# A change to a kernel

A Trainium2 kernel in raw Bass. Each change is traced through the code before it is run; then its result is given, and at the end why.

## The inputs

From the reference program:

~~~python
kernel_name = 'mk_adj_preln_d2_adj_256_968a5a'
_drawn_inputs = setup_inputs
def setup_inputs(seed: int = 0):
    np.random.seed(seed)
    _w = jnp.asarray
    def _rec_inputs():
        import jax
        import jax.numpy as jnp
        _gk = jax.random.key(seed)
        x = -0.0002928 + 1 * jax.random.normal(jax.random.fold_in(_gk, 1), (8, 2048, 256), jnp.float32)
        _w = (1.0 + jnp.arange(2048, dtype=jnp.float32)) ** -0.5
        _w = _w / _w.mean()
        _pij = jnp.clip(0.00195312 * _w[:, None] * _w[None, :], 0.0, 1.0)
        _a = jax.random.uniform(jax.random.fold_in(_gk, 2), (8, 2048, 2048)) < _pij
        adj = _a.astype(jnp.int32)
        return x, adj
    x, adj = _rec_inputs()
    def _L0_gnn_setup():
        import jax, jax.numpy as jnp
        import numpy as np
        NEG_INF = -1000000000.0
        SLOPE = 0.2
        key = jax.random.key(seed)
        k1, k2, k3, k4 = jax.random.split(key, 4)
        B, N, Fin, Fout = (16, 1024, 256, 256)
        h = jax.random.normal(k1, (B, N, Fin), dtype=jnp.float32)
        adj = jax.random.randint(k2, (B, N, N), 0, 2, dtype=jnp.int32)
        W = jax.random.normal(k3, (Fin, Fout), dtype=jnp.float32) * (1.0 / np.sqrt(Fin))
        a = jax.random.normal(k4, (2 * Fout,), dtype=jnp.float32) * (1.0 / np.sqrt(2 * Fout))
        return {'h': h, 'adj': adj, 'W': W, 'a': a}
    _L0_gnn_all = _L0_gnn_setup()
    _L0_gnn_in = {k: v for k, v in _L0_gnn_all.items() if k in ('W', 'a', )}
    del _L0_gnn_all
    def _L1_gnn_setup():
        import jax, jax.numpy as jnp
        import numpy as np
        IN_F = 256
        OUT_F = 256
        ALPHA = 0.2
        def _xavier(key, shape, gain=1.414):
            fan_in, fan_out = (shape[0], shape[1])
            limit = gain * np.sqrt(6.0 / (fan_in + fan_out))
            return jax.random.uniform(key, shape, jnp.float32, -limit, limit)
        key = jax.random.key(seed)
        k1, k2, k3, k4 = jax.random.split(key, 4)
        B, N = (8, 2048)
        h = jax.random.normal(k1, (B, N, IN_F), jnp.float32)
        adj = jax.random.randint(k2, (B, N, N), 0, 2, jnp.int32)
        W = _xavier(k3, (IN_F, OUT_F))
        a = _xavier(k4, (2 * OUT_F, 1))
        return {'h': h, 'adj': adj, 'W': W, 'a': a}
    _L1_gnn_all = _L1_gnn_setup()
    _L1_gnn_in = {k: v for k, v in _L1_gnn_all.items() if k in ('W', 'a', )}
    del _L1_gnn_all
    return {
        "x": x,
        "adj": adj,
        "L0_gnn_W": _L0_gnn_in["W"],
        "L0_gnn_a": _L0_gnn_in["a"],
        "L1_gnn_W": _L1_gnn_in["W"],
        "L1_gnn_a": _L1_gnn_in["a"],
    }
def setup_inputs(seed=0):
    import zlib
    import numpy as np
    out = dict(_drawn_inputs(seed))
    spreads = {}
    factors = {}
    for name, (base, spread) in spreads.items():
        noise = np.random.default_rng([zlib.crc32(name.encode()), seed]).standard_normal(out[name].shape)
        drawn = base * np.exp(spread * noise) if base else spread * noise
        out[name] = jnp.asarray(drawn.astype(out[name].dtype))
    for name, factor in factors.items():
        out[name] = (out[name] * factor).astype(out[name].dtype)
    return out
~~~

## The kernel

This version passes the check below. Parts that the changes do not touch are left out, as marked.

~~~python
from contextlib import ExitStack
import concourse.bass as bass
from concourse import mybir
from concourse.alu_op_type import AluOpType as ALU
F32 = mybir.dt.float32
F32R = mybir.dt.float32r
BF16 = mybir.dt.bfloat16
U8 = mybir.dt.uint8
ACT = mybir.ActivationFunctionType
AX = mybir.AxisListType.X
P = 128
SLOPE = 0.2
EPS = 1e-5
FLOOR = -80.0
class Phase:
    def __init__(self, p, odd, layer, graph, parity):
        self.p, self.odd, self.layer, self.graph, self.parity = p, odd, layer, graph, parity
        self.prev = self.next = None
        self.late_adj = None
        self.early_adj = None
def gat_kernel(nc, x, adj, w_l0, a_l0, w_l1, a_l1, out):
    B, N, F = x.shape
    T = N // P
    CH = 512
    NC = N // CH
    TC = CH // P
    NQ = T // 2
    STEPS = NC * NQ
    COLS = NC * T
    K2 = F // P
    FW = F + 2
    FV = F + 1
    XS = 4
    GS = 4
    NS = 2
    TILE_AT = {1 + (9 * t) // 8: t for t in range(T)}
    STEP_OF = {t: s for s, t in TILE_AT.items()}
    REDUCE_AT = STEP_OF[T - 1] + 3
    FACTOR_AT = REDUCE_AT + 1
    EXP_AT = FACTOR_AT + 2
    SPREAD_AT = EXP_AT + 1
    HIGH_AT = STEPS - NQ + 1
    REST_AT = HIGH_AT + 2
    assert 3 * NQ <= SPREAD_AT < STEPS and EXP_AT < HIGH_AT
    scratch = nc.dram_tensor("beta_rows", (T, P), F32).ap()
# ... lines 46 to 49 left out
    with ctx:
        def sb(name, shape, dt=F32):
            return ctx.enter_context(nc.sbuf_tensor(name, shape, dt))
        def pb(name, shape, dt=F32):
            return ctx.enter_context(nc.psum_tensor(name, shape, dt))
        def sem(name):
            return ctx.enter_context(nc.semaphore(name))
        adj_t = sb("adj_t", [P, 2, T, N], U8)
        adj_in = sb("adj_in", [P, NS, N], BF16)
        xres = sb("xres", [P, 2, T, F])
        x_in = sb("x_in", [P, XS, F])
# ... lines 61 to 63 left out
        v_hi = sb("v_hi", [P, T, FW], F32R)
        v_lo = sb("v_lo", [P, T, FW], F32R)
        beta_b = sb("beta_b", [P, N])
        g_full = sb("g_full", [P, GS, CH])
        g_hi = sb("g_hi", [P, GS, CH], F32R)
        g_lo = sb("g_lo", [P, GS, CH], F32R)
        wcat = sb("wcat", [P, 2, K2, FW])
        ident_f = sb("ident_f", [P, P])
        ident_b = sb("ident_b", [P, P], BF16)
        ones = sb("ones", [P, P])
        hmean_b = sb("hmean_b", [P, K2, P])
        wh_mean = sb("wh_mean", [P, 2, FV])
# ... lines 76 to 94 left out
        r_col = sb("r_col", [P, 2, T])
# ... lines 96 to 99 left out
        acc = [pb(f"acc{t}", [P, 512]) for t in range(TC)]
        ps_h = pb("ps_h", [P, K2, P + P])
        ps_w = pb("ps_w", [P, 512])
        ps_a = [pb(f"ps_a{h}", [P, NQ, P], BF16) for h in range(2)]
        setup_dma = sem("setup_dma")
        consts_made = sem("consts_made")
        wcat_made = sem("wcat_made")
# ... lines 107 to 138 left out
        v_lo_made = sem("v_lo_made")
        g_made = sem("g_made")
        g_hi_made = sem("g_hi_made")
        g_lo_made = sem("g_lo_made")
        col_done = sem("col_done")
        acc_done = sem("acc_done")
        acc_kept = sem("acc_kept")
        fix_steps = sem("fix_steps")
# ... lines 147 to 150 left out
        block = ctx.enter_context(nc.Block())
        def wait(eng, semaphore, value):
            if isinstance(value, int) and value <= 0:
                return
            eng.wait_ge(semaphore, value)
        def make(p, odd, layer, graph):
            return Phase(p, odd, layer, graph, graph % 2)
        def opening():
            a, b, c = make(0, 0, 0, 0), make(1, 1, 0, 1), make(2, 0, 1, 0)
            a.next, b.prev, b.next, c.prev = b, a, c, b
            a.early_adj, a.late_adj = 0, 1
            b.early_adj = 1
            return [a, b]
        def middle(r):
            a, b = make(2 * r, 0, 1, r - 1), make(2 * r + 1, 1, 0, r + 1)
            a.prev, a.next, b.prev = make(2 * r - 1, 1, 0, r), b, a
            b.next = make(2 * r + 2, 0, 1, r)
            a.late_adj, b.early_adj = r + 1, r + 1
            return [a, b]
        def closing():
            a, b = make(2 * B - 2, 0, 1, B - 2), make(2 * B - 1, 1, 1, B - 1)
            a.prev, a.next, b.prev = make(2 * B - 3, 1, 0, B - 1), b, a
            return [a, b]
        def program(eng, phase):
            for ph in opening():
                phase(ph)
            with eng.Fori(1, B - 1) as r:
                for ph in middle(r):
                    phase(ph)
            for ph in closing():
                phase(ph)
        def adj_jobs(ph, s):
            if ph.early_adj is not None and s < 16 and s % 2 == 0:
                return [(ph.early_adj, T // 2 + s // 2)]
            if ph.late_adj is not None and s >= 16 and s % 2 == 0:
                return [(ph.late_adj, (s - 16) // 2)]
            return []
        def before(ph, c):
            return (ph, c - 1) if c else (ph.prev, NC - 1)
        @block.sync
        def _(sp):
            for n, (w, a) in enumerate(((w_l0, a_l0), (w_l1, a_l1))):
                with nc.allow_non_contiguous_dma(reason="rows of W and both halves of a for all partitions"):
                    sp.dma_start(wcat[:, n, :, 0:F], w.rearrange("(k p) o -> p k o", p=P)).then_inc(setup_dma, 16)
                    sp.dma_start(g_full[:, n, :], a.partition_broadcast(P)).then_inc(setup_dma, 16)
            def x_tile(n, graph, t):
                j = 16 * n + t
                wait(sp, h_made, j - XS + 1)
                sp.dma_start(x_in[:, t % XS, :], x_rows[graph, :, t, :]).then_inc(x_loaded[t % XS], 16)
            def residual(graph, parity, c):
                if not (isinstance(graph, int) and graph < 2):
                    sp.wait_ge(out_stored[c], 16 * (graph - 1))
                    sp.wait_ge(out_made, 16 * (graph - 2) + 4 * c + 4)
                sp.dma_start(xres[:, parity, TC * c:TC * c + TC, :],
                             x_rows[graph, :, TC * c:TC * c + TC, :]).then_inc(res_loaded[c], 16)
            def store(graph, parity, c):
                sp.wait_ge(out_made, 16 * graph + 4 * c + 4)
                sp.dma_start(out_rows[graph, :, TC * c:TC * c + TC, :],
                             xres[:, parity, TC * c:TC * c + TC, :]).then_inc(out_stored[c], 16)
            def beta(n):
                sp.wait_ge(beta_kept, n + 1)
                sp.dma_start(scratch, beta_r[:, :]).then_inc(beta_stored, 16)
                sp.wait_ge(beta_stored, 16 * (n + 1))
                lot = 3 * TC
                sp.dma_start(beta_b[:, 0:lot * P],
                             scratch[0:lot, :].rearrange("t p -> (t p)").partition_broadcast(P)).then_inc(beta_in_012, 16)
            def beta_rest(n):
                wait(sp, g_made, COLS * n)
                lot = 3 * TC
                sp.dma_start(beta_b[:, lot * P:N],
                             scratch[lot:T, :].rearrange("t p -> (t p)").partition_broadcast(P)).then_inc(beta_in_3, 16)
            def phase(ph):
                nxt = ph.next
                if ph.layer == 0:
                    for c in range(NC - 1):
                        residual(ph.graph, ph.parity, c)
                if ph.prev is not None and ph.prev.layer == 1:
                    store(ph.prev.graph, ph.prev.parity, NC - 1)
                if ph.layer == 0:
                    residual(ph.graph, ph.parity, NC - 1)
                if nxt is not None and nxt.layer == 0:
                    for t in range(T):
                        x_tile(nxt.p, nxt.graph, t)
                if ph.layer == 1:
                    store(ph.graph, ph.parity, 0)
                if nxt is not None:
                    beta(nxt.p)
                if ph.layer == 1:
                    store(ph.graph, ph.parity, 1)
                    if nxt is None:
                        store(ph.graph, ph.parity, 2)
                if nxt is not None:
                    beta_rest(nxt.p)
                if ph.layer == 1 and nxt is not None:
                    store(ph.graph, ph.parity, 2)
# ... lines 246 to 254 left out
        def _(pool):
            def adj_load(graph, t):
                j = 16 * graph + t
                wait(pool, adj_turned, 2 * (j - NS) + 2)
                pool.dma_start(adj_in[:, t % NS, :], adj_rows[graph, t, :, :]).then_inc(adj_loaded[t % NS], 16)
            adj_load(0, 0)
            adj_load(0, 1)
            nc.gpsimd.memset(ones[:], 1.0)
            nc.gpsimd.memset(minus_half[:], -0.5)
            nc.gpsimd.memset(eps[:], EPS)
            nc.gpsimd.memset(zero[:], 0.0)
            nc.gpsimd.memset(ident_f[:], 0.0).then_inc(consts_made, 1)
            pool.wait_ge(consts_made, 1)
            nc.gpsimd.affine_select(out=ident_f[:], in_=ident_f[:], compare_op=ALU.not_equal, fill=1.0, base=0,
                                    pattern=[[-1, P]], channel_multiplier=1).then_inc(consts_made, 1)
            pool.wait_ge(consts_made, 2)
            nc.gpsimd.tensor_copy(ident_b[:], ident_f[:]).then_inc(consts_made, 1)
            pool.wait_ge(consts_made, 3)
            def tile_rstd(n, t):
                j, q = 16 * n + t, t % 8
                pool.wait_ge(moments_made, j + 1)
                wait(pool, h_made, j - 7)
                col = slice(q, q + 1)
                nc.gpsimd.tensor_tensor(vareps[:, col], moment[:, q, 1:2], eps[:], ALU.add).then_inc(rstd_steps, 1)
                pool.wait_ge(rstd_steps, 4 * j + 1)
                nc.gpsimd.tensor_tensor(rstd[:, col], vareps[:, col], minus_half[:], ALU.pow).then_inc(rstd_steps, 1)
                pool.wait_ge(rstd_steps, 4 * j + 2)
                nc.gpsimd.tensor_tensor(scaled[:, col], moment[:, q, 0:1], rstd[:, col],
                                        ALU.mult).then_inc(rstd_steps, 1)
                pool.wait_ge(rstd_steps, 4 * j + 3)
                nc.gpsimd.tensor_tensor(shift[:, col], zero[:], scaled[:, col], ALU.subtract).then_inc(rstd_steps, 1)
            def phase(ph):
                for s in range(STEPS):
                    for graph, t in adj_jobs(ph, s):
                        adj_load(graph, t)
                    if ph.next is not None and s in TILE_AT:
                        tile_rstd(ph.next.p, TILE_AT[s])
            for t in range(T):
                tile_rstd(0, t)
                if NS <= t + NS < T // 2:
                    adj_load(0, t + NS)
            program(pool, phase)
        @block.vector
        def _(dve):
            def edge_weights(ph, c, kt):
                k = COLS * ph.p + T * c + kt
                if kt == 0:
                    dve.wait_ge(adj_kept, 32 * ph.graph + 8 * c + 8)
                    dve.wait_ge(beta_in_012 if c < NC - 1 else beta_in_3, 16 * (ph.p + 1))
                    dve.wait_ge(factors_made, ph.p + 1)
                wait(dve, g_lo_made, k - GS + 1)
                nc.vector.scalar_tensor_tensor(
                    out=g_full[:, kt % GS, :], in0=beta_b[:, CH * c:CH * c + CH],
                    scalar=r_col[:, ph.odd, kt:kt + 1], in1=adj_t[:, ph.parity, kt, CH * c:CH * c + CH],
                    op0=ALU.max, op1=ALU.mult).then_inc(g_made, 1)
            def edge_weights_ahead(ph, s, i):
                if s + 1 < STEPS:
                    edge_weights(ph, (s + 1) // NQ, 2 * ((s + 1) % NQ) + i)
                elif ph.next is not None:
                    edge_weights(ph.next, 0, i)
            def edge_rest(ph, c, kt):
                k = COLS * ph.p + T * c + kt
                dve.wait_ge(g_hi_made, k + 1)
                wait(dve, col_done, k - GS + 1)
                nc.vector.tensor_tensor(g_lo[:, kt % GS, :], g_full[:, kt % GS, :],
                                        g_hi[:, kt % GS, :].bitcast(F32), ALU.subtract).then_inc(g_lo_made, 1)
            def rows_ready(ph, t):
                if ph.layer == 0:
                    dve.wait_ge(x_loaded[t % XS], 16 * (T // XS * ph.graph + t // XS + 1))
                else:
                    dve.wait_ge(x1_made, 16 * ph.graph + t + 1)
                wait(dve, rstd_steps, 4 * (16 * ph.p + t - 7))
            def tile_stats(ph, t):
                src = x_in[:, t % XS, :] if ph.layer == 0 else xres[:, ph.parity, t, :]
                nc.vector.bn_stats(stat[:, t % 8, :], src).then_inc(stats_made, 1)
            def stats_ready(ph, t):
                dve.wait_ge(stats_made, 16 * ph.p + t + 1)
            def tile_moments(t):
                nc.vector.bn_aggr(moment[:, t % 8, :], stat[:, t % 8, :]).then_inc(moments_made, 1)
            def reduce(n):
                dve.wait_ge(wh_kept, 16 * n + 16)
                nc.vector.tensor_reduce(out=htot[:], in_=hsum[:, :, :], axis=AX, op=ALU.add).then_inc(reduced, 1)
                nc.vector.tensor_reduce(out=fmax[:], in_=wh[:, :, F + 1], axis=AX, op=ALU.max).then_inc(reduced, 1)
            def top(n):
                dve.wait_ge(fmax_turned, n + 1)
                nc.vector.tensor_reduce(out=fmax_top[:], in_=ps_w[0:1, 0:P], axis=AX, op=ALU.max).then_inc(top_made, 1)
            def arguments(n):
                dve.wait_ge(top_spread, n + 1)
                nc.vector.tensor_copy(fmax_all[:], ps_w[:, P:P + 1]).then_inc(fmax_made, 1)
                dve.wait_ge(fmax_made, n + 1)
                nc.vector.tensor_scalar(f2_rel[:], wh[:, :, F + 1], fmax_all[:], FLOOR,
                                        ALU.subtract, ALU.max).then_inc(args_made, 1)
                nc.vector.tensor_scalar(f1_top[:], wh[:, :, F], fmax_all[:], 0.0,
                                        ALU.add, ALU.max).then_inc(args_made, 1)
                dve.wait_ge(args_made, 2 * n + 2)
                nc.vector.memset(wh[:, :, F:F + 1], 1.0).then_inc(one_made, 1)
            def values_rest(n, m):
                for kt in (2 * m, 2 * m + 1):
                    dve.wait_ge(v_hi_made, 16 * n + kt + 1)
                    nc.vector.scalar_tensor_tensor(
                        out=v_lo[:, kt, 0:FV], in0=wh[:, kt, 0:FV], scalar=v_col[:, kt:kt + 1],
                        in1=v_hi[:, kt, 0:FV].bitcast(F32), op0=ALU.mult, op1=ALU.subtract).then_inc(v_lo_made, 1)
            def chunk_end(ph, c, q):
# ... lines 358 to 381 left out
                if q in (5, 7) and ph.layer == 1:
                    lot = (q - 5, q - 4)
                    j = 16 * ph.graph + 4 * c
                    for t in lot:
                        dve.wait_ge(elu_parts, j + t + 1)
                        e = expy[:, t % 2, :]
                        nc.vector.scalar_tensor_tensor(out=e, in0=e, scalar=1.0, in1=acc_sb[:, t, 0:F],
                                                       op0=ALU.min, op1=ALU.add).then_inc(elu_half, 1)
                    for t in lot:
                        dve.wait_ge(elu_half, j + t + 1)
                        row = xres[:, ph.parity, TC * c + t, :]
                        nc.vector.scalar_tensor_tensor(out=row, in0=expy[:, t % 2, :], scalar=-1.0, in1=row,
                                                       op0=ALU.add, op1=ALU.add).then_inc(out_made, 1)
            def phase(ph):
                for s in range(STEPS):
                    c, q = s // NQ, s % NQ
                    has_tile = ph.next is not None and s + 1 in TILE_AT
                    if has_tile:
                        rows_ready(ph.next, TILE_AT[s + 1])
                    edge_weights_ahead(ph, s, 0)
                    if has_tile:
                        tile_stats(ph.next, TILE_AT[s + 1])
                    edge_rest(ph, c, 2 * q)
                    if has_tile:
                        stats_ready(ph.next, TILE_AT[s + 1])
                    edge_weights_ahead(ph, s, 1)
                    edge_rest(ph, c, 2 * q + 1)
                    if has_tile:
                        tile_moments(TILE_AT[s + 1])
                    late, at = before(ph, c)
                    if late is not None:
                        chunk_end(late, at, q)
                    if s < REST_AT + NQ - STEPS and ph.prev is not None:
                        values_rest(ph.p, STEPS - REST_AT + s)
                    if ph.next is not None:
                        if s == REDUCE_AT:
                            reduce(ph.next.p)
                        if s == FACTOR_AT:
                            top(ph.next.p)
                        if s == FACTOR_AT + 1:
                            arguments(ph.next.p)
                        if s >= REST_AT:
                            values_rest(ph.next.p, s - REST_AT)
            dve.wait_ge(setup_dma, 64)
            for n in range(2):
                for k in range(K2):
                    for i in range(2):
                        ins = nc.vector.tensor_tensor_reduce(
                            out=g_full[:, 2 + n, F * i:F * i + F], in0=wcat[:, n, k, 0:F],
                            in1=g_full[:, n, F * i:F * i + F], scale=1.0, scalar=0.0, op0=ALU.mult, op1=ALU.add,
                            accum_out=wcat[:, n, k, F + i:F + i + 1])
                        ins.then_inc(wcat_made, 1)
                        dve.wait_ge(wcat_made, 4 * n + 2 * k + i + 1)
            nc.vector.memset(v_hi[:, :, F + 1:F + 2].bitcast(F32), 1.0)
            nc.vector.memset(v_lo[:, :, F + 1:F + 2].bitcast(F32), 0.0)
            nc.vector.memset(wh_mean[:, :, F:F + 1], 1.0).then_inc(vconst_made, 1)
            dve.wait_ge(vconst_made, 1)
            first = opening()[0]
            for t in range(T):
                rows_ready(first, t)
                tile_stats(first, t)
                stats_ready(first, t)
                tile_moments(t)
            reduce(0)
            top(0)
            arguments(0)
# ... lines 448 to 456 left out
        def _(act):
            def adj_keep(graph, t):
                j = 16 * graph + t
                for h in range(2):
                    act.wait_ge(adj_turned, 2 * j + h + 1)
                    nc.scalar.activation(adj_t[:, graph % 2, NQ * h:NQ * h + NQ, P * t:P * t + P], ps_a[h][:, :, :],
                                         ACT.Copy).then_inc(adj_kept, 1)
            def tile_normalise(ph, t):
                j, q = 16 * ph.p + t, t % 8
                act.wait_ge(rstd_steps, 4 * j + 4)
                wait(act, h_turned, j - 1)
                src = x_in[:, t % XS, :] if ph.layer == 0 else xres[:, ph.parity, t, :]
                nc.scalar.activation(hrow[:, t % 2, :], src, ACT.Relu, bias=shift[:, q:q + 1],
                                     scale=rstd[:, q:q + 1]).then_inc(h_made, 1)
            def tile_columns(ph, t):
                j = 16 * ph.p + t
                act.wait_ge(h_turned, j + 1)
                wait(act, wh_done, j)
                if t == 0:
                    wait(act, reduced, 2 * ph.p)
                for k in range(K2):
                    ins = nc.scalar.activation(hcol[:, k, :], ps_h[:, k, 0:P], ACT.Copy,
                                               accum_out=hsum[:, k, t:t + 1])
                ins.then_inc(hcol_made, 1)
            def tile_keep(ph, t):
                j = 16 * ph.p + t
                act.wait_ge(wh_done, j + 1)
                wait(act, v_lo_made, j - 15)
                nc.scalar.activation(wh[:, t, :], ps_w[:, 0:FW], ACT.Copy).then_inc(wh_kept, 1)
            def factors(ph):
                n = ph.p
                act.wait_ge(args_made, 2 * n + 2)
                nc.scalar.activation(r_col[:, ph.odd, :], f2_rel[:], ACT.Exp, scale=1.0 - SLOPE)
                nc.scalar.activation(v_col[:], f2_rel[:], ACT.Exp, scale=SLOPE)
                nc.scalar.activation(beta_c[:], f1_top[:], ACT.Exp, scale=SLOPE - 1.0).then_inc(factors_made, 1)
                act.wait_ge(reduced, 2 * n + 2)
                for k in range(K2):
                    ins = nc.scalar.activation(hmean_b[:, k, :], ones[:], ACT.Copy, scale=htot[:, k:k + 1])
                ins.then_inc(hmean_made, 1)
            def spread(ph):
                n = ph.p
                act.wait_ge(beta_turned, n + 1)
                wait(act, beta_stored, 16 * n)
                nc.scalar.activation(beta_r[:], ps_w[0:T, 0:P], ACT.Copy).then_inc(beta_kept, 1)
                act.wait_ge(mean_done, n + 1)
                nc.scalar.activation(wh_mean[:, ph.odd, 0:F], ps_h[:, 0, 0:F], ACT.Copy,
                                     scale=1.0 / N).then_inc(mean_kept, 1)
            def values_high(n, m):
                act.wait_ge(one_made, n + 1)
                act.wait_ge(factors_made, n + 1)
                wait(act, col_done, COLS * (n - 1) + 3 * T + 2 * m + 2)
                for kt in (2 * m, 2 * m + 1):
                    nc.scalar.activation(v_hi[:, kt, 0:FV], wh[:, kt, 0:FV], ACT.Copy,
                                         scale=v_col[:, kt:kt + 1]).then_inc(v_hi_made, 1)
            def edge_high(ph, c, kt):
                k = COLS * ph.p + T * c + kt
                act.wait_ge(g_made, k + 1)
                wait(act, col_done, k - GS + 1)
                nc.scalar.activation(g_hi[:, kt % GS, :], g_full[:, kt % GS, :], ACT.Copy).then_inc(g_hi_made, 1)
            def edge_high_ahead(ph, s, i):
                if s + 1 < STEPS:
                    edge_high(ph, (s + 1) // NQ, 2 * ((s + 1) % NQ) + i)
                elif ph.next is not None:
                    edge_high(ph.next, 0, i)
            def acc_keep(ph, c):
                k = NC * ph.p + c
                late, at = before(ph, c)
                if late is not None:
                    act.wait_ge(out_made if late.layer else x1_made, 16 * late.graph + 4 * at + 4)
                for t in range(TC):
                    if t < TC - 1:
                        act.wait_ge(acc_done, 3 * k + t + 1)
                    else:
                        act.wait_ge(col_done, T * (k + 1))
                    nc.scalar.activation(acc_sb[:, t, :], acc[t][:, 0:FW], ACT.Copy).then_inc(acc_kept, 1)
            def elu(ph, c, q):
                k = NC * ph.p + c
                j = 16 * ph.graph + 4 * c
                act.wait_ge(fix_steps, 6 * k + 6)
                for t in (q - 3, q - 2):
                    if t >= 2:
                        act.wait_ge(out_made, j + t - 1)
                    nc.scalar.activation(expy[:, t % 2, :], acc_sb[:, t, 0:F], ACT.Exp, scale=rden[:, t:t + 1])
                    nc.scalar.activation(acc_sb[:, t, 0:F], acc_sb[:, t, 0:F], ACT.Relu,
                                         scale=rden[:, t:t + 1]).then_inc(elu_parts, 1)
            def phase(ph):
                for s in range(STEPS):
                    c, q = s // NQ, s % NQ
                    late, at = before(ph, c)
                    if q == 0 and late is not None:
                        acc_keep(late, at)
                    edge_high_ahead(ph, s, 0)
                    if ph.next is not None:
                        if s - 3 in TILE_AT:
                            tile_keep(ph.next, TILE_AT[s - 3])
                        if s - 2 in TILE_AT:
                            tile_columns(ph.next, TILE_AT[s - 2])
                    edge_high_ahead(ph, s, 1)
                    if ph.next is not None and s in TILE_AT:
                        tile_normalise(ph.next, TILE_AT[s])
                    if late is not None and late.layer == 1 and q in (3, 5):
                        elu(late, at, q)
                    for graph, t in adj_jobs(ph, s):
                        adj_keep(graph, t)
                    if s < HIGH_AT + NQ - STEPS and ph.prev is not None:
                        values_high(ph.p, STEPS - HIGH_AT + s)
                    if ph.next is not None:
                        if s == EXP_AT:
                            factors(ph.next)
                        if s == SPREAD_AT:
                            spread(ph.next)
                        if s >= HIGH_AT:
                            values_high(ph.next.p, s - HIGH_AT)
            first = opening()[0]
            for t in range(T):
                tile_normalise(first, t)
                tile_columns(first, t)
                tile_keep(first, t)
                if t < T // 2:
                    adj_keep(0, t)
            factors(first)
            spread(first)
            for m in range(NQ):
                values_high(0, m)
            for i in range(2):
                edge_high(first, 0, i)
            program(act, phase)
            last = closing()[1]
            acc_keep(last, NC - 1)
# ... lines 586 to 588 left out
        def _(pe):
            def adj_turn(graph, t, h):
                j = 16 * graph + t
                if h == 0:
                    pe.wait_ge(adj_loaded[t % NS], 16 * (8 * graph + t // 2 + 1))
                wait(pe, adj_kept, 2 * j + h - 1)
                for i in range(NQ):
                    kt = NQ * h + i
                    ins = nc.tensor.transpose(ps_a[h][:, i, :], adj_in[:, t % NS, P * kt:P * kt + P], ident_b[:])
                ins.then_inc(adj_turned, 1)
            def tile_turn(n, t):
                j = 16 * n + t
                pe.wait_ge(h_made, j + 1)
                wait(pe, hcol_made, j)
                if t == 0:
                    wait(pe, mean_kept, n)
                for k in range(K2):
                    ins = nc.tensor.transpose(ps_h[:, k, 0:P], hrow[:, t % 2, P * k:P * k + P], ident_f[:])
                ins.then_inc(h_turned, 1)
            def tile_project(ph, t):
                n = ph.p
                j = 16 * n + t
                pe.wait_ge(hcol_made, j + 1)
                wait(pe, wh_kept, j)
                if t == 0:
                    wait(pe, beta_kept, n)
                for k in range(K2):
                    ins = nc.tensor.matmul(ps_w[:, 0:FW], hcol[:, k, :], wcat[:, ph.layer, k, :],
                                           start=(k == 0), stop=(k == K2 - 1))
                ins.then_inc(wh_done, 1)
            def maximum_turn(n):
                pe.wait_ge(reduced, 2 * n + 2)
                nc.tensor.transpose(ps_w[0:1, 0:P], fmax[:], ident_f[:]).then_inc(fmax_turned, 1)
            def maximum_spread(n):
                pe.wait_ge(top_made, n + 1)
                nc.tensor.matmul(ps_w[:, P:P + 1], ones[0:1, :], fmax_top[:], start=True,
                                 stop=True).then_inc(top_spread, 1)
            def spread(ph):
                n = ph.p
                pe.wait_ge(factors_made, n + 1)
                pe.wait_ge(wh_kept, 16 * n + 16)
                nc.tensor.transpose(ps_w[0:T, 0:P], beta_c[:], ident_f[:]).then_inc(beta_turned, 1)
                pe.wait_ge(hmean_made, n + 1)
                for k in range(K2):
                    ins = nc.tensor.matmul(ps_h[:, 0, 0:F], hmean_b[:, k, :], wcat[:, ph.layer, k, 0:F],
                                           start=(k == 0), stop=(k == K2 - 1))
                ins.then_inc(mean_done, 1)
            def attend(ph, c, kt):
                k = COLS * ph.p + T * c + kt
                pe.wait_ge(g_lo_made, k + 1)
                if c == 0:
                    pe.wait_ge(v_lo_made, 16 * ph.p + kt + 1)
                for t in range(TC):
                    if kt == 0:
                        wait(pe, acc_kept, 4 * (NC * ph.p + c) + t - 3)
                    hi = g_hi[:, kt % GS, P * t:P * t + P]
                    lo = g_lo[:, kt % GS, P * t:P * t + P]
                    nc.tensor.matmul(acc[t][:, 0:FW], hi, v_hi[:, kt, :], start=(kt == 0), stop=False)
                    nc.tensor.matmul(acc[t][:, 0:FW], hi, v_lo[:, kt, :], start=False, stop=False)
                    ins = nc.tensor.matmul(acc[t][:, 0:FW], lo, v_hi[:, kt, :], start=False, stop=(kt == T - 1))
                    if kt == T - 1 and t < TC - 1:
                        ins.then_inc(acc_done, 1)
                ins.then_inc(col_done, 1)
            def phase(ph):
                for s in range(STEPS):
                    c, q = s // NQ, s % NQ
                    for i in range(2):
                        attend(ph, c, 2 * q + i)
                        for graph, t in adj_jobs(ph, s):
                            adj_turn(graph, t, i)
                    if ph.next is not None and s - 2 in TILE_AT:
                        tile_project(ph.next, TILE_AT[s - 2])
                    if ph.next is not None and s - 1 in TILE_AT:
                        tile_turn(ph.next.p, TILE_AT[s - 1])
                    if ph.next is not None:
                        if s == REDUCE_AT:
                            maximum_turn(ph.next.p)
                        if s == FACTOR_AT:
                            maximum_spread(ph.next.p)
                        if s == EXP_AT:
                            spread(ph.next)
            pe.wait_ge(consts_made, 3)
            pe.wait_ge(wcat_made, 8)
            pe.wait_ge(vconst_made, 1)
            first = opening()[0]
            for t in range(T):
                tile_turn(0, t)
                tile_project(first, t)
                if t < T // 2:
                    adj_turn(0, t, 0)
                    adj_turn(0, t, 1)
            maximum_turn(0)
            maximum_spread(0)
            spread(first)
            program(pe, phase)
_INS = ["x", "adj", "L0_gnn_W", "L0_gnn_a", "L1_gnn_W", "L1_gnn_a"]
def kernel(**inputs):
# ... lines 686 to 690 left out
    for name in _INS:
# ... lines 692 to 695 left out
        args.append(nc.dram_tensor(f"in_{name}", a.shape, mybir.dt.from_np(a.dtype), kind="ExternalInput").ap())
    shape = arrays["in_x"].shape
    args.append(nc.dram_tensor("out_x", shape, F32, kind="ExternalOutput").ap())
# ... lines 699 to 702 left out
~~~

## The check

Each version is built for the chip and then run in the instruction-level simulator with its race detector on. The run must end, and the outputs must be finite and agree with the reference within bounds. A version can fail by a data race, a semaphore race, a deadlock, NaN or inf, wrong values, a read of memory that it has not written, or a refusal by the build. The simulator fills memory that was never written with NaN and refuses most reads of bytes that still belong to an earlier tile.

## Change 1, to the kernel above

~~~diff
--- before.py
+++ after.py
@@ -6,6 +6,7 @@
 F32R = mybir.dt.float32r
 BF16 = mybir.dt.bfloat16
 U8 = mybir.dt.uint8
+U16 = mybir.dt.uint16
 ACT = mybir.ActivationFunctionType
 AX = mybir.AxisListType.X
 P = 128
@@ -18,6 +19,7 @@
         self.prev = self.next = None
         self.late_adj = None
         self.early_adj = None
+        self.first = isinstance(p, int) and p == 0
 def gat_kernel(nc, x, adj, w_l0, a_l0, w_l1, a_l1, out):
     B, N, F = x.shape
     T = N // P
@@ -31,7 +33,7 @@
     FW = F + 2
     FV = F + 1
     XS = 4
-    GS = 4
+    GS = 2
     NS = 2
     TILE_AT = {1 + (9 * t) // 8: t for t in range(T)}
     STEP_OF = {t: s for s, t in TILE_AT.items()}
@@ -54,7 +56,7 @@
             return ctx.enter_context(nc.psum_tensor(name, shape, dt))
         def sem(name):
             return ctx.enter_context(nc.semaphore(name))
-        adj_t = sb("adj_t", [P, 2, T, N], U8)
+        adj_t = sb("adj_t", [P, 2, NQ, N], U16)
         adj_in = sb("adj_in", [P, NS, N], BF16)
         xres = sb("xres", [P, 2, T, F])
         x_in = sb("x_in", [P, XS, F])
@@ -64,12 +66,12 @@
         v_hi = sb("v_hi", [P, T, FW], F32R)
         v_lo = sb("v_lo", [P, T, FW], F32R)
         beta_b = sb("beta_b", [P, N])
-        g_full = sb("g_full", [P, GS, CH])
-        g_hi = sb("g_hi", [P, GS, CH], F32R)
-        g_lo = sb("g_lo", [P, GS, CH], F32R)
+        g_full = sb("g_full", [P, GS, 2, CH])
+        g_hi = sb("g_hi", [P, GS, 2, CH], F32R)
+        g_lo = sb("g_lo", [P, GS, 2, CH], F32R)
         wcat = sb("wcat", [P, 2, K2, FW])
         ident_f = sb("ident_f", [P, P])
-        ident_b = sb("ident_b", [P, P], BF16)
+        ident_b = sb("ident_b", [P, 2, P], BF16)
         ones = sb("ones", [P, P])
         hmean_b = sb("hmean_b", [P, K2, P])
         wh_mean = sb("wh_mean", [P, 2, FV])
@@ -100,7 +102,7 @@
         acc = [pb(f"acc{t}", [P, 512]) for t in range(TC)]
         ps_h = pb("ps_h", [P, K2, P + P])
         ps_w = pb("ps_w", [P, 512])
-        ps_a = [pb(f"ps_a{h}", [P, NQ, P], BF16) for h in range(2)]
+        ps_a = [pb(f"ps_a{h}", [P, NQ // 2, P]) for h in range(2)]
         setup_dma = sem("setup_dma")
         consts_made = sem("consts_made")
         wcat_made = sem("wcat_made")
@@ -140,7 +142,7 @@
         g_made = sem("g_made")
         g_hi_made = sem("g_hi_made")
         g_lo_made = sem("g_lo_made")
-        col_done = sem("col_done")
+        pair_done = sem("pair_done")
         acc_done = sem("acc_done")
         acc_kept = sem("acc_kept")
         fix_steps = sem("fix_steps")
@@ -158,7 +160,7 @@
         def opening():
             a, b, c = make(0, 0, 0, 0), make(1, 1, 0, 1), make(2, 0, 1, 0)
             a.next, b.prev, b.next, c.prev = b, a, c, b
-            a.early_adj, a.late_adj = 0, 1
+            a.late_adj = 1
             b.early_adj = 1
             return [a, b]
         def middle(r):
@@ -180,6 +182,8 @@
             for ph in closing():
                 phase(ph)
         def adj_jobs(ph, s):
+            if ph.first and s < T - TC:
+                return [(0, TC + s)]
             if ph.early_adj is not None and s < 16 and s % 2 == 0:
                 return [(ph.early_adj, T // 2 + s // 2)]
             if ph.late_adj is not None and s >= 16 and s % 2 == 0:
@@ -192,7 +196,7 @@
             for n, (w, a) in enumerate(((w_l0, a_l0), (w_l1, a_l1))):
                 with nc.allow_non_contiguous_dma(reason="rows of W and both halves of a for all partitions"):
                     sp.dma_start(wcat[:, n, :, 0:F], w.rearrange("(k p) o -> p k o", p=P)).then_inc(setup_dma, 16)
-                    sp.dma_start(g_full[:, n, :], a.partition_broadcast(P)).then_inc(setup_dma, 16)
+                    sp.dma_start(g_full[:, 0, n, :], a.partition_broadcast(P)).then_inc(setup_dma, 16)
             def x_tile(n, graph, t):
                 j = 16 * n + t
                 wait(sp, h_made, j - XS + 1)
@@ -268,8 +272,9 @@
             nc.gpsimd.affine_select(out=ident_f[:], in_=ident_f[:], compare_op=ALU.not_equal, fill=1.0, base=0,
                                     pattern=[[-1, P]], channel_multiplier=1).then_inc(consts_made, 1)
             pool.wait_ge(consts_made, 2)
-            nc.gpsimd.tensor_copy(ident_b[:], ident_f[:]).then_inc(consts_made, 1)
-            pool.wait_ge(consts_made, 3)
+            nc.gpsimd.tensor_copy(ident_b[:, 0, :], ident_f[:]).then_inc(consts_made, 1)
+            nc.gpsimd.tensor_scalar(ident_b[:, 1, :], ident_f[:], 256.0, None, ALU.mult).then_inc(consts_made, 1)
+            pool.wait_ge(consts_made, 4)
             def tile_rstd(n, t):
                 j, q = 16 * n + t, t % 8
                 pool.wait_ge(moments_made, j + 1)
@@ -291,33 +296,34 @@
                         tile_rstd(ph.next.p, TILE_AT[s])
             for t in range(T):
                 tile_rstd(0, t)
-                if NS <= t + NS < T // 2:
-                    adj_load(0, t + NS)
+                if t % 4 == 3 and t // 4 + NS < TC:
+                    adj_load(0, t // 4 + NS)
             program(pool, phase)
         @block.vector
         def _(dve):
             def edge_weights(ph, c, kt):
-                k = COLS * ph.p + T * c + kt
+                m, i = kt // 2, kt % 2
                 if kt == 0:
                     dve.wait_ge(adj_kept, 32 * ph.graph + 8 * c + 8)
                     dve.wait_ge(beta_in_012 if c < NC - 1 else beta_in_3, 16 * (ph.p + 1))
                     dve.wait_ge(factors_made, ph.p + 1)
-                wait(dve, g_lo_made, k - GS + 1)
+                if i == 0:
+                    wait(dve, g_lo_made, STEPS * ph.p + NQ * c + m - GS + 1)
+                byte = adj_t[:, ph.parity, m, CH * c:CH * c + CH].bitcast(U8)[:, i:2 * CH:2]
                 nc.vector.scalar_tensor_tensor(
-                    out=g_full[:, kt % GS, :], in0=beta_b[:, CH * c:CH * c + CH],
-                    scalar=r_col[:, ph.odd, kt:kt + 1], in1=adj_t[:, ph.parity, kt, CH * c:CH * c + CH],
-                    op0=ALU.max, op1=ALU.mult).then_inc(g_made, 1)
+                    out=g_full[:, m % GS, i, :], in0=beta_b[:, CH * c:CH * c + CH],
+                    scalar=r_col[:, ph.odd, kt:kt + 1], in1=byte, op0=ALU.max, op1=ALU.mult).then_inc(g_made, 1)
             def edge_weights_ahead(ph, s, i):
                 if s + 1 < STEPS:
                     edge_weights(ph, (s + 1) // NQ, 2 * ((s + 1) % NQ) + i)
                 elif ph.next is not None:
                     edge_weights(ph.next, 0, i)
-            def edge_rest(ph, c, kt):
-                k = COLS * ph.p + T * c + kt
+            def edge_rest(ph, s):
+                k = STEPS * ph.p + s
                 dve.wait_ge(g_hi_made, k + 1)
-                wait(dve, col_done, k - GS + 1)
-                nc.vector.tensor_tensor(g_lo[:, kt % GS, :], g_full[:, kt % GS, :],
-                                        g_hi[:, kt % GS, :].bitcast(F32), ALU.subtract).then_inc(g_lo_made, 1)
+                wait(dve, pair_done, k - GS + 1)
+                nc.vector.tensor_tensor(g_lo[:, s % GS, :, :], g_full[:, s % GS, :, :],
+                                        g_hi[:, s % GS, :, :].bitcast(F32), ALU.subtract).then_inc(g_lo_made, 1)
             def rows_ready(ph, t):
                 if ph.layer == 0:
                     dve.wait_ge(x_loaded[t % XS], 16 * (T // XS * ph.graph + t // XS + 1))
@@ -401,11 +407,10 @@
                     edge_weights_ahead(ph, s, 0)
                     if has_tile:
                         tile_stats(ph.next, TILE_AT[s + 1])
-                    edge_rest(ph, c, 2 * q)
+                    edge_weights_ahead(ph, s, 1)
                     if has_tile:
                         stats_ready(ph.next, TILE_AT[s + 1])
-                    edge_weights_ahead(ph, s, 1)
-                    edge_rest(ph, c, 2 * q + 1)
+                    edge_rest(ph, s)
                     if has_tile:
                         tile_moments(TILE_AT[s + 1])
                     late, at = before(ph, c)
@@ -427,8 +432,8 @@
                 for k in range(K2):
                     for i in range(2):
                         ins = nc.vector.tensor_tensor_reduce(
-                            out=g_full[:, 2 + n, F * i:F * i + F], in0=wcat[:, n, k, 0:F],
-                            in1=g_full[:, n, F * i:F * i + F], scale=1.0, scalar=0.0, op0=ALU.mult, op1=ALU.add,
+                            out=g_full[:, 1, n, F * i:F * i + F], in0=wcat[:, n, k, 0:F],
+                            in1=g_full[:, 0, n, F * i:F * i + F], scale=1.0, scalar=0.0, op0=ALU.mult, op1=ALU.add,
                             accum_out=wcat[:, n, k, F + i:F + i + 1])
                         ins.then_inc(wcat_made, 1)
                         dve.wait_ge(wcat_made, 4 * n + 2 * k + i + 1)
@@ -437,11 +442,13 @@
             nc.vector.memset(wh_mean[:, :, F:F + 1], 1.0).then_inc(vconst_made, 1)
             dve.wait_ge(vconst_made, 1)
             first = opening()[0]
-            for t in range(T):
-                rows_ready(first, t)
-                tile_stats(first, t)
-                stats_ready(first, t)
-                tile_moments(t)
+            for t in range(T + 1):
+                if t < T:
+                    rows_ready(first, t)
+                    tile_stats(first, t)
+                if t:
+                    stats_ready(first, t - 1)
+                    tile_moments(t - 1)
             reduce(0)
             top(0)
             arguments(0)
@@ -459,7 +466,8 @@
                 j = 16 * graph + t
                 for h in range(2):
                     act.wait_ge(adj_turned, 2 * j + h + 1)
-                    nc.scalar.activation(adj_t[:, graph % 2, NQ * h:NQ * h + NQ, P * t:P * t + P], ps_a[h][:, :, :],
+                    nc.scalar.activation(adj_t[:, graph % 2, NQ // 2 * h:NQ // 2 * (h + 1), P * t:P * t + P],
+                                         ps_a[h][:, :, :],
                                          ACT.Copy).then_inc(adj_kept, 1)
             def tile_normalise(ph, t):
                 j, q = 16 * ph.p + t, t % 8
@@ -504,20 +512,20 @@
             def values_high(n, m):
                 act.wait_ge(one_made, n + 1)
                 act.wait_ge(factors_made, n + 1)
-                wait(act, col_done, COLS * (n - 1) + 3 * T + 2 * m + 2)
+                wait(act, pair_done, STEPS * (n - 1) + 3 * NQ + m + 1)
                 for kt in (2 * m, 2 * m + 1):
                     nc.scalar.activation(v_hi[:, kt, 0:FV], wh[:, kt, 0:FV], ACT.Copy,
                                          scale=v_col[:, kt:kt + 1]).then_inc(v_hi_made, 1)
-            def edge_high(ph, c, kt):
-                k = COLS * ph.p + T * c + kt
-                act.wait_ge(g_made, k + 1)
-                wait(act, col_done, k - GS + 1)
-                nc.scalar.activation(g_hi[:, kt % GS, :], g_full[:, kt % GS, :], ACT.Copy).then_inc(g_hi_made, 1)
-            def edge_high_ahead(ph, s, i):
+            def edge_high(ph, s):
+                k = STEPS * ph.p + s
+                act.wait_ge(g_made, 2 * k + 2)
+                wait(act, pair_done, k - GS + 1)
+                nc.scalar.activation(g_hi[:, s % GS, :, :], g_full[:, s % GS, :, :], ACT.Copy).then_inc(g_hi_made, 1)
+            def edge_high_ahead(ph, s):
                 if s + 1 < STEPS:
-                    edge_high(ph, (s + 1) // NQ, 2 * ((s + 1) % NQ) + i)
+                    edge_high(ph, s + 1)
                 elif ph.next is not None:
-                    edge_high(ph.next, 0, i)
+                    edge_high(ph.next, 0)
             def acc_keep(ph, c):
                 k = NC * ph.p + c
                 late, at = before(ph, c)
@@ -527,7 +535,7 @@
                     if t < TC - 1:
                         act.wait_ge(acc_done, 3 * k + t + 1)
                     else:
-                        act.wait_ge(col_done, T * (k + 1))
+                        act.wait_ge(pair_done, NQ * (k + 1))
                     nc.scalar.activation(acc_sb[:, t, :], acc[t][:, 0:FW], ACT.Copy).then_inc(acc_kept, 1)
             def elu(ph, c, q):
                 k = NC * ph.p + c
@@ -545,13 +553,12 @@
                     late, at = before(ph, c)
                     if q == 0 and late is not None:
                         acc_keep(late, at)
-                    edge_high_ahead(ph, s, 0)
                     if ph.next is not None:
                         if s - 3 in TILE_AT:
                             tile_keep(ph.next, TILE_AT[s - 3])
                         if s - 2 in TILE_AT:
                             tile_columns(ph.next, TILE_AT[s - 2])
-                    edge_high_ahead(ph, s, 1)
+                    edge_high_ahead(ph, s)
                     if ph.next is not None and s in TILE_AT:
                         tile_normalise(ph.next, TILE_AT[s])
                     if late is not None and late.layer == 1 and q in (3, 5):
@@ -568,18 +575,20 @@
                         if s >= HIGH_AT:
                             values_high(ph.next.p, s - HIGH_AT)
             first = opening()[0]
-            for t in range(T):
-                tile_normalise(first, t)
-                tile_columns(first, t)
-                tile_keep(first, t)
-                if t < T // 2:
-                    adj_keep(0, t)
+            for t in range(T + 2):
+                if t < T:
+                    tile_normalise(first, t)
+                if 1 <= t <= T:
+                    tile_columns(first, t - 1)
+                if t >= 2:
+                    tile_keep(first, t - 2)
+                if t % 4 == 1 and t < T:
+                    adj_keep(0, t // 4)
             factors(first)
             spread(first)
             for m in range(NQ):
                 values_high(0, m)
-            for i in range(2):
-                edge_high(first, 0, i)
+            edge_high(first, 0)
             program(act, phase)
             last = closing()[1]
             acc_keep(last, NC - 1)
@@ -592,9 +601,11 @@
                 if h == 0:
                     pe.wait_ge(adj_loaded[t % NS], 16 * (8 * graph + t // 2 + 1))
                 wait(pe, adj_kept, 2 * j + h - 1)
-                for i in range(NQ):
-                    kt = NQ * h + i
-                    ins = nc.tensor.transpose(ps_a[h][:, i, :], adj_in[:, t % NS, P * kt:P * kt + P], ident_b[:])
+                for m in range(NQ // 2):
+                    for i in range(2):
+                        kt = NQ * h + 2 * m + i
+                        ins = nc.tensor.matmul(ps_a[h][:, m, :], adj_in[:, t % NS, P * kt:P * kt + P],
+                                               ident_b[:, i, :], start=(i == 0), stop=(i == 1))
                 ins.then_inc(adj_turned, 1)
             def tile_turn(n, t):
                 j = 16 * n + t
@@ -633,27 +644,29 @@
                     ins = nc.tensor.matmul(ps_h[:, 0, 0:F], hmean_b[:, k, :], wcat[:, ph.layer, k, 0:F],
                                            start=(k == 0), stop=(k == K2 - 1))
                 ins.then_inc(mean_done, 1)
-            def attend(ph, c, kt):
-                k = COLS * ph.p + T * c + kt
-                pe.wait_ge(g_lo_made, k + 1)
-                if c == 0:
-                    pe.wait_ge(v_lo_made, 16 * ph.p + kt + 1)
+            def attend(ph, s, i):
+                c, q = s // NQ, s % NQ
+                kt = 2 * q + i
+                if i == 0:
+                    pe.wait_ge(g_lo_made, STEPS * ph.p + s + 1)
+                    if c == 0:
+                        pe.wait_ge(v_lo_made, 16 * ph.p + kt + 2)
                 for t in range(TC):
                     if kt == 0:
                         wait(pe, acc_kept, 4 * (NC * ph.p + c) + t - 3)
-                    hi = g_hi[:, kt % GS, P * t:P * t + P]
-                    lo = g_lo[:, kt % GS, P * t:P * t + P]
+                    hi = g_hi[:, q % GS, i, P * t:P * t + P]
+                    lo = g_lo[:, q % GS, i, P * t:P * t + P]
                     nc.tensor.matmul(acc[t][:, 0:FW], hi, v_hi[:, kt, :], start=(kt == 0), stop=False)
                     nc.tensor.matmul(acc[t][:, 0:FW], hi, v_lo[:, kt, :], start=False, stop=False)
                     ins = nc.tensor.matmul(acc[t][:, 0:FW], lo, v_hi[:, kt, :], start=False, stop=(kt == T - 1))
                     if kt == T - 1 and t < TC - 1:
                         ins.then_inc(acc_done, 1)
-                ins.then_inc(col_done, 1)
+                if i == 1:
+                    ins.then_inc(pair_done, 1)
             def phase(ph):
                 for s in range(STEPS):
-                    c, q = s // NQ, s % NQ
                     for i in range(2):
-                        attend(ph, c, 2 * q + i)
+                        attend(ph, s, i)
                         for graph, t in adj_jobs(ph, s):
                             adj_turn(graph, t, i)
                     if ph.next is not None and s - 2 in TILE_AT:
@@ -667,16 +680,19 @@
                             maximum_spread(ph.next.p)
                         if s == EXP_AT:
                             spread(ph.next)
-            pe.wait_ge(consts_made, 3)
-            pe.wait_ge(wcat_made, 8)
+            pe.wait_ge(consts_made, 4)
+            first = opening()[0]
+            for t in range(T + 1):
+                if t < T:
+                    tile_turn(0, t)
+                if t == 1:
+                    pe.wait_ge(wcat_made, 8)
+                if t:
+                    tile_project(first, t - 1)
+                if t % 4 == 1 and t < T:
+                    adj_turn(0, t // 4, 0)
+                    adj_turn(0, t // 4, 1)
             pe.wait_ge(vconst_made, 1)
-            first = opening()[0]
-            for t in range(T):
-                tile_turn(0, t)
-                tile_project(first, t)
-                if t < T // 2:
-                    adj_turn(0, t, 0)
-                    adj_turn(0, t, 1)
             maximum_turn(0)
             maximum_spread(0)
             spread(first)
~~~

### Trace

1. Hunks in order.
 - `U16`, `Phase.first`: new names.
 - `GS` 4 to 2; `adj_t` becomes [P,2,8,2048] U16; `g_full/g_hi/g_lo` become [P,2,2,512]; `ident_b` becomes [P,2,P].
 - `ps_a` becomes fp32 [P,4,128]; `col_done` becomes `pair_done`.
 - `opening`, `adj_jobs`: graph 0 tiles 4..15 move to steps 0..11 of phase 0.
 - SP: `a` goes to `g_full[:,0,n]`. Pool: a second identity times 256, `consts_made` to 4, fewer early loads.
 - DVE: weights per byte, `edge_rest` per pair, reordered step, setup scratch, skewed opening.
 - ACT: `adj_keep` destination, `values_high`, `edge_high`, `acc_keep` counts, step order, skewed opening.
 - PE: matmul pairs in `adj_turn`, `attend` per pair, skewed opening with moved waits.

2. Constants: T=16, NQ=8, NC=4, STEPS=32, TC=4. `TILE_AT` maps steps 1..8 to tiles 0..7 and 10..17 to 8..15. REDUCE 20, FACTOR 21, EXP 23, SPREAD 24, HIGH 25, REST 27.

3. Space. `adj_t` is 65536 bytes before and after, and the g buffers stay at 8192 each. Only `ident_b` grows, by 256. Adding up the rest, with omitted shapes inferred from use: adj_in 8192, xres 32768, x_in 4096, hrow 2048, hcol 1024, wh 16512, v_hi and v_lo 33024, beta_b 8192, g 24576, wcat 4128, ident_f, ident_b and ones 1536, hmean_b 1024, wh_mean 2056, acc_sb 4128, expy 2048, beta_r 512, small columns about 1200. The total is about 212,600 against about 208 KiB. It is close but fits. One omitted buffer is unnamed, so a small doubt stays. PSUM: 4 + ps_h 1 + ps_w 1 + 2 for `ps_a` (4*128*4 = 2048 bytes each) = 8 banks.

4. Does the packed transpose survive the zero region? For m=0, i=0 `start` clears the bits of the bank and overwrites; i=1 adds `256 *` the next block on set bits. For m=1 the start clears bits only, and the Trainium skill's PSUM page says data outside the write stays. No group is open when the next starts, so all four groups hold a0 + 256*a1. Values 0, 1, 256, 257 are exact, and 256 is exact in bf16.

5. Does the byte decode match? `kt = NQ*h + 2*m + i`, written to row 4h+m of `adj_t`, i.e. kt//2. DVE reads row `m = kt // 2` and byte `i = kt % 2`; the low byte holds a0. `[:, i:2*CH:2]` gives 512 elements for i=0 (0..1022) and for i=1 (1..1023). The narrow U16 write is to SBUF, so the PSUM write rule is not touched.

6. `adj_turn` hazards: `adj_kept >= 2*j + h - 1` is the keep of (j-1, h), so the bank is free. `adj_in` reuse waits `adj_turned >= 2*(j-2)+2`. Both still count one increment per half.

7. Constants: `ident_b[:,0]` and `[:,1]` are both written after `consts_made` 2, and PE waits 4. Pool does both, and the only later wait is for 4. The tensor_scalar is SBUF only, legal on Pool. PE's `wcat_made` 8 wait now stands before the first `tile_project`; `tile_turn(0,0)` and `(0,1)` read only hrow and ident_f. The `vconst_made` wait precedes any read of `v_hi` column F+1.

8. Setup scratch: DVE reads `g_full[:,0,n]` after `setup_dma` 64 and writes `g_full[:,1,n]`, each followed by a `wcat_made` wait. The first weights into slot 0 come later on DVE.

9. Edge ring, pair k, slots k%2 (NQ and STEPS are even, so `q % GS`, `m % GS`, `s % GS` agree). DVE weights k wait `g_lo_made >= k-1`: pair k-2's rest is done, and that rest waited for ACT's read through `g_hi_made`. Is i=1 unguarded? It follows i=0 in the same queue, behind the same wait. ACT `edge_high` waits `g_made >= 2k+2` and `pair_done >= k-1`, so PE has finished k-2, and PE had waited on g_lo, which read g_hi. DVE rest waits `g_hi_made >= k+1` and `pair_done >= k-1`, which frees g_lo. PE waits `g_lo_made >= k+1` before i=0, covering both halves.

10. Can this shallower ring deadlock? Step s: DVE makes weights s+1 (needs its own rest s-1), then rest s, needing g_hi s from ACT step s-1 and PE step s-2. PE step s needs rest s. ACT step s needs weights s+1 and PE step s-1. All dependencies go backward. At s=31 the next phase's pair 0 has k=32(p+1), consistent.

11. ACT's `tile_keep` and `tile_columns` now precede `edge_high_ahead`. At s=3: columns(0) needs h_turned 1, from PE step 2, after attend(2), fed by g_hi from ACT step 1. At s=4: keep(0) needs project at PE step 3, fed by columns at ACT 3. At s=20: keep(15) needs PE 19. No cycle appears.

12. Chunk boundary: ACT s=8 `acc_keep` waits `pair_done >= 8`, PE steps 0..7, whose g_hi came by ACT step 6. PE s=8 waits `acc_kept >= t+1` per bank. The last chunk is kt=15, i=1, so the `pair_done` increment falls on the acc[3] matmul. elu at q=5 waits for `out_made` from DVE step 5, which needs only g_hi made by ACT step 4. The omitted part of `chunk_end` is not judged.

13. Values: `values_high` waits `32(n-1)+24+m+1`, the last PE reader of rows 2m, 2m+1. For next at s=25, m=0 this is PE step 24. `v_lo_made >= 16p+kt+2` at kt=10 needs m=5, which DVE does at s=0; m=7 falls at s=2. Satisfied before PE steps 5 and 7.

14. `beta_rest` waits `g_made >= 64n`: weights still increment twice per pair, 64 a phase. Is `beta_b[0:1536]` free in `beta`? ACT's spread at s=24 follows `edge_high` waits covering weights of pair 24, hence chunks 0..2.

15. Adjacency schedule in phase 0. Opening loads: 0, 1, then 2 at Pool t=3 (adj_turned 2, PE t=1), 3 at t=7 (adj_turned 4, PE t=5, needing h_made 6, whose rstd is already issued). PE turns 0..3 at t=1,5,9,13; ACT keeps at the same t. `adj_kept` 8 meets chunk 0. Then tile 4+s at step s: Pool's load waits for tile 2+s turned, PE step s-2. Chunk 1's wait of 16, at DVE s=7, is met by ACT s=3; 24 at s=15 by ACT s=7; 32 at s=23 by ACT s=11. Steps 16..30 then load graph 1 in order. In the Fori body `p` is not an int, so `first` is false.

16. Later overwrites: `late_adj` shares parity with the graph being read. At s=16 ACT writes tile 0 columns after waiting `g_made` for pair 17, so the readers of chunks 0 and 1 are past.

17. Skewed opening: ACT norm(t), columns(t-1), keep(t-2); PE turn(t), project(t-1). For t=2: norm(2) needs h_turned 1; columns(1) needs h_turned 2 and wh_done 1; keep(0) needs wh_done 1; project(1) needs hcol_made 2 and wh_kept 1. The last trip, t=17, keeps tile 15. hrow, hcol, ps_h and ps_w each have a wait for the prior reader. DVE's stats(t) ahead of moments(t-1) uses other slots; slot reuse waits for `rstd_steps` of t-8. x tile t needs norm(t-4), whose moments came at DVE t-3.

18. Weighing: no fault found. The riskiest new access is DVE's byte view of the packed U16 adjacency, closed by `adj_kept, 32 * ph.graph + 8 * c + 8` and the matching `4h+m` row. Remaining doubt is the tight SBUF total and builder acceptance. The forecast is a pass.

Verdict before the run: it passes the check (chance of passing: 84 in 100).

### Result

The version passed the check.

## Why change 1 passed

A near version deadlocked:

~~~text
DeadlockException: Deadlock detected!
simulate(): machine quiescent with 26 timeline(s) still parked — deadlock:
  core 0 I-2034: parked on SemWait { wait: SyncWait { sync_type: semaphore, id: 144, ant_name: Some("v_hi_made"), wait_mode: sem_ge_imm, wait_value: Some(1), wait_reg: None }, receive_overhead_ns: 7 }
  core 0 I-5918: parked on SemWait { wait: SyncWait { sync_type: semaphore, id: 118, ant_name: Some("adj_turned"), wait_mode: sem_ge_imm, wait_value: Some(9), wait_reg: None }, receive_overhead_ns: 8 }
[cut]
~~~

From that version to this one:

~~~diff
--- before.py
+++ after.py
@@ -583,5 +583,5 @@
                 if t >= 2:
                     tile_keep(first, t - 2)
-                if t % 4 == 1:
+                if t % 4 == 1 and t < T:
                     adj_keep(0, t // 4)
             factors(first)
@@ -690,5 +690,5 @@
                 if t:
                     tile_project(first, t - 1)
-                if t % 4 == 1:
+                if t % 4 == 1 and t < T:
                     adj_turn(0, t // 4, 0)
                     adj_turn(0, t // 4, 1)
~~~

The easiest place to break is the skewed opening: ACT now runs `for t in range(T + 2)`, t = 0..17. Five trips satisfy `t % 4 == 1`: 1, 5, 9, 13, 17. The guard `and t < T` drops t = 17, so ACT keeps adjacency tiles 0..3. PE's trips run only to 16 and turn the same tiles at 1, 5, 9, 13, giving `adj_turned` 8.

Without the guard ACT also reaches `adj_keep(0, 4)`, whose first wait is 2*4 + 0 + 1 = 9, the value I-5918 is parked on. Tile 4 is first turned in PE's phase 0, step 0, after `attend`. That needs `v_lo_made`, which DVE produces after `v_hi_made`; ACT would make it in `values_high(0, m)`, later in its own stream. I-2034, likely DVE's `values_rest`, is parked on `v_hi_made` 1. PE stops even before that attend: `spread(first)` waits for `factors_made` 1, which ACT makes in `factors(first)`, also after the opening loop. The shortest cycle is therefore ACT to PE to ACT, and DVE is held up by the same stalled ACT stream.

The deciding rule comes from the code: these waits sit in program order on each engine. In this version step 0 of `program` handles tile 4 on ACT after all `values_high(0, m)` calls and `edge_high(first, 0)`, so the attend has what it needs.

On a chip. No chip run of this version is shown, and a pass in the simulator leaves that open.

The trace in hindsight. The forecast was right. Step 15 decides it: "ACT keeps at the same t" is true, but the guard at t = 17 is not quoted, and step 17 says of that trip only that it "keeps tile 15".

Step 12 is false in "which needs only g_hi made by ACT step 4": that DVE work in `chunk_end` also waits for `elu_parts` (from ACT's q = 3), and `edge_rest` ahead of it waits for `pair_done`; no cycle follows.

Step 16 is false for phase 0 in "shares parity with the graph being read": graph 0 is read from parity 0 and graph 1 goes to parity 1. It holds for `middle`.

Step 3 rested on inferred shapes; its sum recounts to 212,600. The pass settles the build and space doubts there and in step 18.

To carry over. When an opening loop is skewed by lengthening it per engine, list on each engine the trips that meet every modulo condition, the added trips included, and match each wait with an increment issued before that engine's partners need its later work.
